# A change to a kernel

A Trainium2 kernel in Tile for eight cores. Each change is traced through the code before it is run; then its result is given, and at the end why.

## The inputs

From the reference program:

~~~python
kernel_name = 'mk_macaron_d1_jaxref_r8_d34b66'
~~~

The reference program's inputs, by name, type and shape, before any split over the cores:

~~~text
L0_attn_hidden_states: bfloat16 [1, 2048, 512]
L0_attn_Wq: bfloat16 [4096, 512]
L0_attn_Wk: bfloat16 [1024, 512]
L0_attn_Wv: bfloat16 [1024, 512]
L0_attn_Wo: bfloat16 [512, 4096]
L0_attn_Wg: bfloat16 [4096, 512]
L0_attn_Win: bfloat16 [32, 512]
L0_attn_dt_bias: bfloat16 [32]
L0_attn_A_log_bias: bfloat16 [32]
L0_attn_gnorm_w: bfloat16 [128]
L0_ffn_router_weight: bfloat16 [64, 512]
L0_ffn_router_bias: bfloat16 [64]
L0_ffn_expert_bias: bfloat16 [64, 512]
~~~

## The kernel

This version passes the check below.

~~~python
import numpy as np
import ml_dtypes
import concourse.bass as bass
import concourse.tile as tile
from concourse import mybir
BF = mybir.dt.bfloat16
F32 = mybir.dt.float32
ACT = mybir.ActivationFunctionType
ALU = mybir.AluOpType
PSUM = bass.MemoryType.PSUM
DRAM = bass.MemoryType.DRAM
GROUPS = [list(range(8))]
CORES = ("core_a", "core_b", "hbm")
P = 128
HID = 512
L = 2048
NCH = 16
NH = 4
def input_shard_spec():
    return {
        "L0_attn_Wq": (CORES, None),
        "L0_attn_Wk": (CORES, None),
        "L0_attn_Wv": (CORES, None),
        "L0_attn_Wg": (CORES, None),
        "L0_attn_Win": (CORES, None),
        "L0_attn_dt_bias": (CORES,),
        "L0_attn_A_log_bias": (CORES,),
        "L0_attn_Wo": (None, CORES),
    }
def _tables():
    inv = 1.0 / 10000.0 ** (np.arange(0, P, 2, dtype=np.float32) / P)
    ang = np.arange(L, dtype=np.float32)[None, :] * inv.astype(np.float32)[:, None]
    cos = np.concatenate([np.cos(ang), np.cos(ang)], 0)
    sin = np.concatenate([-np.sin(ang), np.sin(ang)], 0)
    idx = np.arange(P)
    b16 = lambda a: np.ascontiguousarray(a.astype(ml_dtypes.bfloat16))
    sel = np.zeros((P, 8, P), np.float32)
    for n in range(8):
        for s in range(8):
            for t in range(16):
                sel[s * 16 + t, n, n * 16 + t] = 1.0
    return dict(
        cs=b16(np.stack([cos, sin], 1)),
        ident=b16(np.eye(P)),
        ident32=np.eye(P, dtype=np.float32),
        ones=b16(np.full((P, P), 1.0 / P)),
        sel=b16(sel),
        tri=(idx[:, None] <= idx[None, :]).astype(np.float32),
        one32=np.ones((P, P), np.float32),
        mask=np.where(idx[None, :] >= idx[:, None], 0.0, -1e30).astype(np.float32),
    )
def kernel(tc: tile.TileContext, ins: dict, outs: list) -> None:
    from contextlib import ExitStack
    nc = tc.nc
    out = outs[0]
    x_d = ins["L0_attn_hidden_states"]
    with ExitStack() as es:
        const = es.enter_context(tc.tile_pool(name="const", bufs=1))
        big = es.enter_context(tc.tile_pool(name="big", bufs=1))
        work = es.enter_context(tc.tile_pool(name="work", bufs=2))
        small = es.enter_context(tc.tile_pool(name="small", bufs=4))
        psum = es.enter_context(tc.tile_pool(name="psum", bufs=1, space=PSUM))
        dram = es.enter_context(tc.tile_pool(name="dram", bufs=1, space=DRAM))
        def pst(tag, bufs, shape=(P, 512), dt=F32):
            return psum.tile(list(shape), dt, name="ps_" + tag, tag=tag, bufs=bufs)
        ET = mybir.EngineType
        es.enter_context(
            tc.manual_schedule(engines={ET.Activation, ET.PE, ET.DVE, ET.Pool, ET.SP})
        )
        nc.scalar.preload_act_table_set("natural_log_exp_and_others")
        pid = nc.sync.partition_id()
        xv = x_d.rearrange("o (a n r t) h -> (o r) a n t h", a=2, n=8, r=8, t=16)
        xb = []
        for a in range(2):
            t = big.tile([P, HID], BF, name=f"xb{a}", tag="vw", bufs=7)
            nc.sync.dma_start(
                out=t[:],
                in_=xv[bass.ds(pid, 1), a].rearrange("o n t h -> (o n) t h"),
            )
            xb.append(t)
        tab = _tables()
        def load_const(name, dt, q):
            arr = tab[name]
            d = nc.inline_tensor(arr, name=f"c_{name}")
            t = const.tile(list(arr.shape), dt, name=name)
            q.dma_start(out=t[:], in_=d[:])
            return t
        def load_in(name, shape, src, q=nc.sync):
            t = const.tile(shape, BF, name=name)
            q.dma_start(out=t[:], in_=src)
            return t
        def load_w(key, rows):
            nt = rows // P
            tag = {"Wq": "ktok", "Wg": "vtok", "Wo": "gate", "Wv": "vw", "Wk": "vw"}[key]
            t = big.tile([P, nt, HID], BF, name="raw_" + key, tag=tag, bufs={"gate": 4, "vw": 7}.get(tag, 1))
            nc.sync.dma_start(
                out=t[:], in_=ins["L0_attn_" + key].rearrange("(a p) h -> p a h", p=P)
            )
            return t
        ident = load_const("ident", BF, nc.gpsimd)
        rw = load_in("rw", [64, HID], ins["L0_ffn_router_weight"][:, :], nc.scalar)
        rbB = load_in("rbB", [P, 64], ins["L0_ffn_router_bias"][:].partition_broadcast(P))
        eb = load_in("eb", [64, HID], ins["L0_ffn_expert_bias"][:, :])
        wv = load_w("Wv", 128)
        win = load_in("raw_Win", [NH, HID], ins["L0_attn_Win"][:, :])
        wk = load_w("Wk", 128)
        wq = load_w("Wq", 512)
        wg = load_w("Wg", 512)
        gw = load_in("gw", [P, 1], ins["L0_attn_gnorm_w"][:].unsqueeze(1))
        alog = load_in("alog", [P, NH], ins["L0_attn_A_log_bias"][:].partition_broadcast(P))
        dtb = load_in("dtb", [P, NH], ins["L0_attn_dt_bias"][:].partition_broadcast(P))
        wo = load_w("Wo", 512)
        tri = load_const("tri", F32, nc.gpsimd)
        one32 = load_const("one32", F32, nc.gpsimd)
        ident32 = load_const("ident32", F32, nc.gpsimd)
        ones = load_const("ones", BF, nc.gpsimd)
        mask = load_const("mask", F32, nc.gpsimd)
        cs_t = load_const("cs", BF, nc.sync)
        sel = load_const("sel", BF, nc.sync)
        eps = const.tile([P, 1], F32, name="eps")
        nc.vector.memset(eps[:], 1e-5)
        sl = lambda i: slice(i * P, (i + 1) * P)
        rot = [0]
        def alt(shape=(P, 512), dt=F32):
            tags = [("y", 2), ("s", 1), ("c", 1), ("ss", 1), ("y", 2), ("o", 1)]
            t = tags[rot[0] % 6]
            rot[0] += 1
            return pst(t[0], t[1], shape, dt)
        rwT = const.tile([P, 4, 64], BF, name="rwT")
        rwT32 = const.tile([P, 4, 64], F32, name="rwT32")
        nws = const.tile([P, 64], F32, name="nws")
        neg1 = const.tile([P, P], BF, name="neg1")
        nc.vector.memset(neg1[:], -1.0)
        def w_r():
            pt = alt((P, 4, 64), BF)
            for kt in range(4):
                nc.tensor.transpose(pt[:, kt, :], rw[:, sl(kt)], ident[:64, :64])
            nc.scalar.copy(rwT[:], pt[:])
        def w_r2():
            pn = alt((P, 64))
            for kt in range(4):
                nc.tensor.matmul(
                    pn[:], neg1[:], rwT[:, kt, :], start=kt == 0, stop=kt == 3
                )
            nc.scalar.copy(nws[:], pn[:])
        def ln_stats(src, n=P):
            st = small.tile([P, 6], F32, name="st", tag="st")
            nc.vector.bn_stats(st[:n], src)
            mv = small.tile([P, 2], F32, name="mv", tag="mv")
            nc.vector.bn_aggr(mv[:n], st[:n])
            yield 0
            rs = small.tile([P, 1], F32, name="rs", tag="rs")
            nc.scalar.activation(rs[:n], mv[:n, 1:2], ACT.Ln, bias=eps[:n])
            nc.scalar.activation(rs[:n], rs[:n], ACT.Exp, scale=-0.5)
            return mv, rs
        def normed_T(src, mv, rs, dst, n=P):
            h = work.tile([P, HID], BF, name="h", tag="h")
            nc.vector.tensor_scalar(
                h[:n], src, mv[:n, 0:1], rs[:n], op0=ALU.subtract, op1=ALU.mult
            )
            yield 0
            p = pst("proj", 2, (P, 4, P), BF)
            for kt in range(4):
                nc.tensor.transpose(p[:, kt, :n], h[:n, sl(kt)], ident[:n, :n])
            (nc.scalar.copy if n == P else nc.vector.tensor_copy)(dst, p[:, :, :n])
        def ffn_steps(src, dst, n=P, ps=None):
            lo = src.dtype == BF
            pj = ps or (lambda shape=(P, 512), dt=F32: pst("proj", 2, shape, dt))
            p = alt((P, 4, P), BF) if lo else pj((P, 4, P))
            idt = ident if lo else ident32
            for kt in range(4):
                nc.tensor.transpose(p[:, kt, :n], src[:, sl(kt)], idt[:n, :n])
            xT = work.tile([P, 4, P], BF if lo else F32, name="xT", tag="xT" if lo else "x2T", bufs=2 if lo else 1)
            nc.scalar.copy(xT[:, :, :n], p[:, :, :n])
            yield 0
            mv, rs = yield from ln_stats(src, n)
            if ps:
                xc = work.tile([P, HID], F32, name="xc", tag="lt", bufs=1)
                nc.vector.tensor_scalar(xc[:n], src, mv[:n, 0:1], None, op0=ALU.subtract)
            yield 0
            pl = (alt if lo else pj)((P, 64))
            wt = rwT if lo else rwT32
            for kt in range(4):
                nc.tensor.matmul(
                    pl[:n], xT[:, kt, :n], wt[:, kt, :], start=kt == 0, stop=kt == 3
                )
            yield 1
            lg = small.tile([P, 64], F32, name="lg", tag="lg", bufs=2)
            nc.vector.scalar_tensor_tensor(
                lg[:n], nws[:n], mv[:n, 0:1], pl[:n], op0=ALU.mult, op1=ALU.add
            )
            nc.vector.scalar_tensor_tensor(
                lg[:n], lg[:n], rs[:n], rbB[:n], op0=ALU.mult, op1=ALU.add
            )
            m8 = small.tile([P, 8], F32, name="m8", tag="m8")
            nc.vector.max(m8[:n], lg[:n])
            nm = small.tile([P, 1], F32, name="nm", tag="nm")
            nc.vector.tensor_scalar(nm[:n], m8[:n, 0:1], -1.0, None, op0=ALU.mult)
            ex = small.tile([P, 64], F32, name="ex", tag="ex", bufs=2)
            z = small.tile([P, 1], F32, name="z", tag="z")
            nc.scalar.activation(ex[:n], lg[:n], ACT.Exp, bias=nm[:n], accum_out=z[:n])
            yield 1
            w = small.tile([P, 64], BF, name="w", tag="w")
            ws = small.tile([P, 1], F32, name="ws", tag="ws")
            nc.vector.scalar_tensor_tensor(
                w[:n], lg[:n], m8[:n, 7:8], ex[:n], op0=ALU.is_ge, op1=ALU.mult,
                accum_out=ws[:n],
            )
            pw = pj((64, P), BF)
            nc.tensor.transpose(pw[:, :n], w[:n], ident[:n, :n])
            s2 = small.tile([P, 1], F32, name="s2", tag="s2")
            nc.vector.tensor_scalar(z[:n], z[:n], 2.0, None, op0=ALU.mult)
            nc.vector.reciprocal(s2[:n], z[:n])
            u = small.tile([P, 1], F32, name="u", tag="u")
            nc.vector.scalar_tensor_tensor(
                u[:n], ws[:n], s2[:n], rs[:n], op0=ALU.mult, op1=ALU.mult
            )
            yield 0
            wT = small.tile([64, P], BF, name="wT", tag="wT")
            nc.vector.tensor_copy(wT[:, :n], pw[:, :n])
            yield 0
            pm = pj()
            nc.tensor.matmul(pm[:n], wT[:, :n], eb[:], start=True, stop=True)
            t = work.tile([P, HID], F32, name="t", tag="fft", bufs=2)
            if not ps:
                c = small.tile([P, 1], F32, name="c", tag="c")
                nc.vector.tensor_scalar(
                    c[:n], mv[:n, 0:1], u[:n], -1.0, op0=ALU.mult, op1=ALU.mult
                )
                nc.vector.tensor_scalar(u[:n], u[:n], 1.0, None, op0=ALU.add)
                nc.vector.tensor_scalar(
                    t[:n], src, u[:n], c[:n], op0=ALU.mult, op1=ALU.add
                )
            else:
                yield 0
                nc.vector.scalar_tensor_tensor(
                    t[:n], xc[:n], u[:n], src, op0=ALU.mult, op1=ALU.add
                )
            yield 1
            nc.vector.scalar_tensor_tensor(
                dst, pm[:n], s2[:n], t[:n], op0=ALU.mult, op1=ALU.add
            )
        def exchange(cc, k, dst, src, pattern, repeat):
            kw = dict(repeat=pattern) if repeat else dict(rearrange=pattern)
            inc = cc.remote_dma_broadcast_einops(dst, src, remote_sem=cc.sems[k], **kw)
            cc.wait_inc(cc.sems[k], inc, acquire=[dst])
        evs = [big.tile([P, 8, 4, P], BF, name=f"ev{a}", tag=f"ev{a}") for a in range(2)]
        every = [big.tile([P, 4, 8, P], BF, name=f"hc{a}", tag=f"hc{a}") for a in range(2)]
        x1 = [big.tile([P, HID], F32, name=f"x1_{a}") for a in range(2)]
        x1c = big.tile([64, HID], F32, name="x1c")
        cc1 = es.enter_context(ExitStack())
        ccg = cc1.enter_context(
            tc.collective(replica_groups=GROUPS, shared_outs=[e[:] for e in evs], sems=2)
        )
        def pre(a):
            t = x1[a]
            yield from ffn_steps(xb[a][:], t[:])
            mv, rs = yield from ln_stats(t[:])
            yield 1
            hn = work.tile([P, 4, P], BF, name="hn", tag="hn")
            yield from normed_T(t[:], mv, rs, hn[:])
            exchange(ccg, a, evs[a][:], hn[:], "R p k f -> S p R k f", True)
            yield 1
        def wT4(dst, srcs, scale=None):
            p = alt((P, 4, P), BF)
            for i, s in enumerate(srcs):
                nc.tensor.transpose(p[:, i, :], s, ident[:])
            if scale is None:
                nc.scalar.copy(dst, p[:])
            else:
                nc.scalar.activation(dst, p[:], ACT.Copy, scale=scale)
        wvT = const.tile([P, 4, 132], BF, name="wvT")
        wkT = const.tile([P, 4, P], BF, name="wkT")
        wgT = const.tile([P, NH, 4, P], BF, name="wgT")
        wqT = const.tile([P, NH, 4, P], BF, name="wqT")
        woT = const.tile([P, NH, HID], BF, name="woT")
        gw32 = const.tile([P, 1], F32, name="gw32")
        nA = const.tile([P, NH], F32, name="nA")
        def w_v():
            wT4(wvT[:, :, 0:P], [wv[:, 0, sl(k)] for k in range(4)])
            pw_ = alt((P, 4, NH), BF)
            for kt in range(4):
                nc.tensor.transpose(pw_[:, kt, :], win[:, sl(kt)], ident[:NH, :NH])
            nc.scalar.copy(wvT[:, :, P : P + NH], pw_[:])
        def w_k():
            wT4(wkT[:], [wk[:, 0, sl(k)] for k in range(4)])
        def w_g(h):
            wT4(wgT[:, h], [wg[:, h, sl(k)] for k in range(4)])
        def w_q(h):
            wT4(wqT[:, h], [wq[:, h, sl(k)] for k in range(4)])
        def w_o(h):
            wT4(
                woT[:, h, :].rearrange("p (a b) -> p a b", a=4),
                [wo[:, k, sl(h)] for k in range(4)],
                gw32[:],
            )
        def hcopy(a):
            for kt in range(4):
                nc.vector.tensor_copy(
                    every[a][:, kt].rearrange("p n (r t) -> p n r t", r=8),
                    evs[a][:, :, kt, :].rearrange("p r (n t) -> p n r t", n=8),
                )
        recv = [big.tile([P, 8, HID], BF, name=f"recv{a}") for a in range(2)]
        gate, qT, qe, vw, dec = {}, {}, {}, {}, {}
        ktok = big.tile([P, NCH, P], BF, name="ktok", tag="ktok")
        vtok = big.tile([P, NCH, P], BF, name="vtok", tag="vtok")
        bcol = big.tile([P, NCH, NH], F32, name="bcol")
        cdec = big.tile([P, NCH, NH], F32, name="cdec")
        wcol = big.tile([P, NCH, NH], F32, name="wcol")
        def grp(g, kt):
            n0 = (g % 2) * 64
            return evs[g // 2][:, :, kt, n0 : n0 + 64].rearrange(
                "p r (n t) -> p n r t", n=4
            )
        zt = small.tile([P, NCH, NH], F32, name="zt", tag="zt", bufs=1)
        def v_dt(n2):
            p = alt((P, 2, 256))
            c0 = n2 * 2
            for j in range(2):
                for kt in range(4):
                    nc.tensor.matmul(
                        p[:, j, 0:132],
                        every[c0 // 8][:, kt, c0 % 8 + j, :],
                        wvT[:, kt, :],
                        start=kt == 0,
                        stop=kt == 3,
                    )
            nc.scalar.copy(vtok[:, c0 : c0 + 2, :], p[:, :, 0:P])
            nc.vector.tensor_tensor(
                zt[:, c0 : c0 + 2, :],
                p[:, :, P : P + NH],
                dtb[:].unsqueeze(1).broadcast_to([P, 2, NH]),
                op=ALU.add,
            )
        def dt_chain():
            W = NCH * NH
            s32 = lambda nm: small.tile([P, NCH, NH], F32, name=nm, tag=nm, bufs=1)
            fl = lambda t: t[:].rearrange("p a b -> p (a b)")
            na = s32("na")
            nc.vector.scalar_tensor_tensor(
                na[:], zt[:], -1.0, zt[:], op0=ALU.mult, op1=ALU.min
            )
            nc.scalar.activation(na[:], na[:], ACT.Exp)
            nc.scalar.activation(na[:], na[:], ACT.Ln, bias=1.0)
            dt = s32("dt")
            nc.vector.scalar_tensor_tensor(
                dt[:], zt[:], 0.0, na[:], op0=ALU.max, op1=ALU.add
            )
            g = s32("g")
            nc.vector.tensor_tensor(
                g[:], dt[:], nA[:].unsqueeze(1).broadcast_to([P, NCH, NH]), op=ALU.mult
            )
            nc.vector.tensor_scalar(dt[:], dt[:], 1e-18, None, op0=ALU.max)
            yield
            pg = alt((P, 2, W))
            nc.tensor.matmul(pg[:, 0, :], tri[:], fl(g), start=True, stop=True)
            nc.tensor.matmul(pg[:, 1, :], one32[:], fl(g), start=True, stop=True)
            Gc = s32("Gc")
            nc.vector.tensor_copy(fl(Gc), pg[:, 0, :])
            nc.scalar.activation(dt[:], dt[:], ACT.Ln)
            nc.scalar.activation(fl(cdec), pg[:, 1, :], ACT.Exp)
            yield
            pr = alt((W, P))
            nc.tensor.transpose(pr[:], fl(Gc), ident32[:])
            grow = small.tile([W, P], F32, name="grow", tag="grow", bufs=1)
            nc.vector.tensor_copy(grow[:], pr[:])
            erow = small.tile([W, P], BF, name="erow", tag="erow", bufs=1)
            nc.scalar.activation(erow[:], pr[:], ACT.Exp)
            nc.gpsimd.dma_start(out=gd[:], in_=grow[:])
            nc.gpsimd.dma_start(out=ed[:], in_=erow[:])
            nc.vector.tensor_tensor(bcol[:], dt[:], Gc[:], op=ALU.subtract)
            wl = s32("wl")
            nc.vector.tensor_tensor(fl(wl), pg[:, 1, :], fl(bcol), op=ALU.add)
            nc.scalar.activation(wcol[:], wl[:], ACT.Exp)
        gd = dram.tile([NCH * NH, P], F32, name="gd")
        ed = dram.tile([NCH * NH, P], BF, name="ed")
        def fetch(pair, which, store, q=nc.sync):
            if pair >= NCH // 2:
                return
            src = (gd, ed)[which]
            rs = slice(pair * 8, pair * 8 + 8)
            t = work.tile(
                [P, 8 * P], (F32, BF)[which], name=("Gb", "eGb")[which], tag=("Gb", "eGb")[which]
            )
            q.dma_start(
                out=t[:], in_=src[rs, :].rearrange("a b -> (a b)").partition_broadcast(P)
            )
            store[pair] = t[:].rearrange("p (n h i) -> p n h i", n=2, h=NH)
        def gate_mm(g, h):
            if g not in gate:
                gate[g] = big.tile([P, NH, 512], BF, name="gate", tag="gate", bufs=4)
            p = alt()
            for kt in range(4):
                nc.tensor.matmul(
                    p[:], wgT[:, h, kt, :], grp(g, kt), start=kt == 0, stop=kt == 3
                )
            return g, h, p
        def gate_act(g, h, p):
            nc.scalar.activation(gate[g][:, h, :], p[:], ACT.Silu)
        def gate_unit(g, h):
            gate_act(*gate_mm(g, h))
        def qk_unit(g, h, early=False):
            if g not in qT:
                qT[g] = big.tile([P, NH + 1, 512], BF, name="qT", tag="qT", bufs=3)
            raw = work.tile([P, 512], BF, name="raw", tag="raw", bufs=4)
            sw = work.tile([P, 512], BF, name="sw", tag="sw", bufs=4)
            p = alt() if early else pst("proj", 2)
            for kt in range(4):
                w = wkT[:, kt, :] if h == 4 else wqT[:, h, kt, :]
                nc.tensor.matmul(p[:], w, grp(g, kt), start=kt == 0, stop=kt == 3)
            nc.scalar.copy(raw[:], p[:])
            nc.sync.dma_start(out=sw[0:64], in_=raw[64:128])
            nc.sync.dma_start(out=sw[64:128], in_=raw[0:64])
            return g, h, raw, sw
        def rope(unit):
            g, h, raw, sw = unit
            gs = slice(g * 512, (g + 1) * 512)
            nc.vector.tensor_tensor(raw[:], raw[:], cs_t[:, 0, gs], op=ALU.mult)
            nc.vector.tensor_tensor(sw[:], sw[:], cs_t[:, 1, gs], op=ALU.mult)
            nc.vector.tensor_tensor(qT[g][:, h, :], raw[:], sw[:], op=ALU.add)
        def k_transpose(g):
            p = pst("proj", 2, (P, 4, P), BF)
            for j in range(4):
                nc.tensor.transpose(p[:, j, :], qT[g][:, NH, sl(j)], ident[:])
            nc.vector.tensor_copy(ktok[:, g * 4 : g * 4 + 4, :], p[:])
        Gbs, eGbs, gms = {}, {}, {}
        def p_gm(c):
            if c >= NCH:
                return
            gm = work.tile([P, NH, P], F32, name="gm", tag="gm")
            nc.gpsimd.tensor_tensor(
                gm[:],
                Gbs[c // 2][:, c % 2],
                mask[:].unsqueeze(1).broadcast_to([P, NH, P]),
                op=ALU.add,
            )
            gms[c] = gm
        def a_dec(c):
            if c >= NCH:
                return
            gm = gms.pop(c)
            dec[c] = big.tile([P, NH, P], BF, name="dec", tag="dec", bufs=5)
            for h in range(NH):
                nc.scalar.activation(
                    dec[c][:, h, :], gm[:, h, :], ACT.Exp, bias=bcol[:, c, h : h + 1]
                )
        def p_vw(c):
            if c >= NCH - 1:
                return
            vw[c] = big.tile([P, NH, P], BF, name="vw", tag="vw", bufs=7)
            nc.gpsimd.tensor_tensor(
                vw[c][:],
                vtok[:, c, :].unsqueeze(1).broadcast_to([P, NH, P]),
                wcol[:, c, :].unsqueeze(2).broadcast_to([P, NH, P]),
                op=ALU.mult,
            )
        def p_qe(c):
            if c >= NCH:
                return
            if c > 0:
                qe[c] = big.tile([P, NH, P], BF, name="qe", tag="qe", bufs=3)
                nc.vector.tensor_tensor(
                    qe[c][:],
                    qT[c // 4][:, 0:NH, sl(c % 4)],
                    eGbs[c // 2][:, c % 2],
                    op=ALU.mult,
                )
        state = {}
        def t_scores(c):
            if c >= NCH:
                return
            cs = sl(c % 4)
            qt = qT[c // 4]
            ps = pst("s", 1, (P, NH, P))
            nc.tensor.matmul(ps[:], qt[:, NH, cs], qt[:, 0:NH, cs], start=True, stop=True)
            state["s", c] = ps
        def v_sd(c):
            if c >= NCH:
                return
            sd = work.tile([P, NH, P], BF, name="sd", tag="sd")
            nc.vector.tensor_tensor(sd[:], state.pop(("s", c))[:], dec[c][:], op=ALU.mult)
            state["sd", c] = sd
        def t_y(c):
            py = pst("y", 2, (P, NH, P))
            nc.tensor.matmul(
                py[:], vtok[:, c, :], state.pop(("sd", c))[:], start=True, stop=c == 0
            )
            if c > 0:
                sb = state["S"]
                for h in range(NH):
                    nc.tensor.matmul(
                        py[:, h, :], sb[:, h, :], qe[c][:, h, :], start=False, stop=h == NH - 1
                    )
            state["py", c] = py
        def t_cs(c):
            if c >= NCH - 1:
                return
            pc = pst("c", 1, (P, NH, P))
            nc.tensor.matmul(pc[:], ktok[:, c, :], vw[c][:], start=True, stop=True)
            state["pc"] = pc
        def p_S(c):
            if c >= NCH - 1 or c == 0:
                return
            tmp = work.tile([P, NH, P], F32, name="tmp", tag="tmp", bufs=1)
            nc.gpsimd.tensor_tensor(
                tmp[:],
                state["S"][:],
                cdec[:, c, :].unsqueeze(2).broadcast_to([P, NH, P]),
                op=ALU.mult,
            )
            state["tmp"] = tmp
        def v_S(c):
            if c >= NCH - 1:
                return
            pc = state.pop("pc")
            sb = work.tile([P, NH, P], BF, name="sb", tag="sb")
            if c == 0:
                nc.vector.tensor_copy(sb[:], pc[:])
            else:
                nc.vector.tensor_tensor(sb[:], pc[:], state.pop("tmp")[:], op=ALU.add)
            state["S"] = sb
        def a_sq(c):
            sq = work.tile([P, NH, P], BF, name="sq", tag="sq")
            nc.scalar.activation(sq[:], state["py", c][:], ACT.Square)
            state["sq", c] = sq
        def v_yg(c):
            yg = work.tile([P, NH, P], BF, name="yg", tag="yg", bufs=3)
            nc.vector.tensor_tensor(
                yg[:], state.pop(("py", c))[:], gate[c // 4][:, :, sl(c % 4)], op=ALU.mult
            )
            state["yg", c] = yg
        def t_ss(c):
            pss = pst("ss", 1, (P, NH, P))
            nc.tensor.matmul(
                pss[:], ones[:], state.pop(("sq", c))[:], start=True, stop=True
            )
            state["ss", c] = pss
        def a_rr(c):
            lt = work.tile([P, NH, P], F32, name="lt", tag="lt", bufs=1)
            nc.scalar.activation(lt[:], state.pop(("ss", c))[:], ACT.Ln, bias=eps[:])
            rr = work.tile([P, NH, P], BF, name="rr", tag="rr")
            nc.scalar.activation(rr[:], lt[:], ACT.Exp, scale=-0.5)
            state["rr", c] = rr
        def v_yn(c):
            if c < 0:
                return
            yg = state["yg", c]
            nc.vector.tensor_tensor(yg[:], yg[:], state.pop(("rr", c))[:], op=ALU.mult)
        def t_o(c):
            if c < 0:
                return
            yg = state.pop(("yg", c))
            po = pst("o", 1)
            for h in range(NH):
                nc.tensor.matmul(
                    po[:], yg[:, h, :], woT[:, h, :], start=h == 0, stop=h == NH - 1
                )
            state["po", c] = po
        def a_ob(c):
            if c < 0:
                return
            if c % 2 == 0:
                state["o"] = work.tile([P, 2, HID], BF, name="ob", tag="ob")
            nc.scalar.copy(state["o"][:, c % 2, :], state.pop(("po", c))[:])
        def send(c, lone=False):
            if c < 0 or (c % 2 == 0 and not lone):
                return
            n = c % 8
            lo = n if lone else n - 1
            exchange(
                cc,
                c - 7 if lone else c // 2,
                recv[c // 8][:, lo : n + 1, :],
                state["o"][:, lo % 2 : n % 2 + 1, :],
                "R (S t) c f -> S (R t) c f",
                False,
            )
        ov = out.rearrange("o (a n r t) h -> (o a) n t r h", a=2, n=8, r=8, t=16)
        def finish_steps(a, n0, n1, res, k, ps=None):
            np_ = (n1 - n0) * 16
            pa = (ps or (lambda: pst("proj", 2)))()
            for n in range(n0, n1):
                nc.tensor.matmul(
                    pa[:np_],
                    sel[:, n - n0, :np_],
                    recv[a][:, n, :],
                    start=n == n0,
                    stop=n == n1 - 1,
                )
                if n % 2:
                    yield 0
            x2 = work.tile([P, HID], F32, name="x2", tag="x2", bufs=2)
            nc.vector.tensor_tensor(x2[:np_], pa[:np_], res, op=ALU.add)
            yield 1
            ob = work.tile([P, HID], BF, name="fo", tag="fo", bufs=2)
            yield from ffn_steps(x2[:np_], ob[:np_], np_, ps)
            yield 0
            exchange(cc, 9 + k, fin[a][n0 * 16 : n1 * 16], ob[:np_], "R p f -> S p R f", True)
            yield 1
            for n in range(n0, n1):
                q = nc.scalar if k == 2 and n % 2 else nc.sync
                q.dma_start(out=ov[a, n], in_=fin[a][n * 16 : (n + 1) * 16])
            yield 1
        pend = []
        def U(g, h):
            pend.append(qk_unit(g, h, True))
        def R():
            rope(pend.pop(0))
        gates = [(g, h) for g in range(4) for h in range(NH)]
        def ng(n=1):
            for _ in range(n):
                gate_unit(*gates.pop(0))
        G_ = dict(A=pre(0), B=pre(1))
        W_ = dict(r=w_r, n=w_r2, v=w_v, k=w_k)
        for w_ in """
            A1 A2 A3 r n A4 B1 B2 B3 A5 A6 v A7 A8 k q0 A9 q1 B4 A10 A11 A12 B5
            q2 B6 B7 q3 g0 B8 g1 B9 g2 g3 B10 U4 B11 B12 h U0
        """.split():
            if w_[0] in "AB":
                next(G_[w_[0]], None)
            elif w_[0] == "q":
                w_q(int(w_[1]))
            elif w_[0] == "g":
                w_g(int(w_[1]))
            elif w_[0] == "U":
                U(0, int(w_[1]))
            elif w_[0] == "h":
                hcopy(0)
            else:
                W_[w_]()
        nc.vector.tensor_copy(rwT32[:], rwT[:])
        nc.sync.dma_start(out=x1c[:], in_=x1[1][64:128])
        nc.vector.tensor_copy(gw32[:], gw[:])
        nc.scalar.activation(nA[:], alog[:], ACT.Exp)
        nc.vector.tensor_scalar(nA[:], nA[:], -1.0, None, op0=ALU.mult)
        cc1.close()
        for n2 in range(4):
            v_dt(n2)
        U(0, 1)
        U(0, 2)
        hcopy(1)
        R()
        for n2 in range(4, 8):
            v_dt(n2)
        fin = [
            big.tile([P, 8, HID], BF, name=f"fin{a}", tag=f"hc{a}") for a in range(2)
        ]
        cc = es.enter_context(
            tc.collective(
                replica_groups=GROUPS,
                shared_outs=[t[:] for t in recv + fin],
                sems=12,
            )
        )
        va = dt_chain()
        next(va)
        U(0, 3)
        next(va)
        R()
        U(1, 4)
        list(va)
        R()
        U(1, 0)
        R()
        fetch(0, 0, Gbs, nc.gpsimd)
        fetch(0, 1, eGbs, nc.gpsimd)
        U(1, 1)
        R()
        U(1, 2)
        R()
        U(1, 3)
        R()
        w_o(0)
        w_o(1)
        p_gm(0)
        p_gm(1)
        k_transpose(0)
        U(2, 4)
        R()
        w_o(2)
        w_o(3)
        R()
        G = [gate_mm(*gates.pop(0))]
        a_dec(0)
        G.append(gate_mm(*gates.pop(0)))
        a_dec(1)
        fetch(1, 0, Gbs)
        fetch(1, 1, eGbs)
        G.append(gate_mm(*gates.pop(0)))
        G.append(gate_mm(*gates.pop(0)))
        for g_ in G:
            gate_act(*g_)
        while pend:
            R()
        p_qe(0)
        p_qe(1)
        p_vw(0)
        p_vw(1)
        p_gm(2)
        p_gm(3)
        ng(1)
        fetch(2, 0, Gbs)
        fetch(2, 1, eGbs)
        k_transpose(1)
        ng(9)
        for c in range(2, 6):
            p_vw(c)
        t_scores(0)
        v_sd(0)
        ng(2)
        nc.scalar.preload_act_table_set("natural_log_exp_and_others")
        U(2, 0)
        a_dec(2)
        U(2, 1)
        units = [(2, 2), (2, 3)] + [(3, h) for h in (4, 0, 1, 2, 3)]
        fa = finish_steps(0, 0, 8, x1[0][:], 0)
        fa_at = {(8, 0): 1, (8, 1): 1, (9, 1): 1, (10, 1): 2, (11, 0): 1, (11, 1): 2,
                 (12, 0): 1, (12, 1): 1, (13, 0): 1, (13, 1): 2, (14, 0): 2, (14, 1): 1}
        def fa_step(c, i):
            for _ in range(fa_at.get((c, i), 0)):
                next(fa)
        done_k = [2]
        for c in range(NCH):
            t_y(c)
            t_scores(c + 1)
            t_cs(c)
            t_o(c - 2)
            p_S(c)
            a_sq(c)
            a_dec(c + 3)
            v_sd(c + 1)
            v_S(c)
            v_yn(c - 1)
            fa_step(c, 0)
            if c == 15:
                next(fb)
            t_ss(c)
            a_ob(c - 2)
            a_rr(c)
            v_yg(c)
            if pend:
                u = pend.pop(0)
                rope(u)
                if u[1] == 4:
                    done_k.append(u[0])
            if units and c in (0, 1, 3, 4, 5, 6, 8):
                pend.append(qk_unit(*units.pop(0)))
            if done_k and c % 4 == 2:
                k_transpose(done_k.pop(0))
            p_qe(c + 2)
            p_vw(c + 6)
            p_gm(c + 4)
            send(c - 2)
            if c % 2 == 0:
                if c:
                    fetch(c // 2 + 2, 1, eGbs)
                fetch(c // 2 + 3, 0, Gbs)
            fa_step(c, 1)
            if c == 14:
                fb = finish_steps(1, 0, 4, x1[1][0:64], 1)
                next(fb)
                next(fb)
                next(fb)
            if c == 15:
                next(fb)
                next(fb)
        ptags = [0]
        def palt(shape=(P, 512), dt=F32):
            t = [("s", 1), ("y", 2), ("c", 1), ("y", 2), ("ss", 1)][ptags[0] % 5]
            ptags[0] += 1
            return pst(t[0], t[1], shape, dt)
        fc = finish_steps(1, 4, 8, x1c[:], 2, palt)
        c = NCH
        def o1(): t_o(c - 2)
        def o2(): t_o(c - 1)
        def yn(): v_yn(c - 1)
        def b1():
            a_ob(c - 2)
            send(c - 2, True)
        def b2():
            a_ob(c - 1)
            send(c - 1, True)
        ev_ = dict(o=o1, p=o2, y=yn, b=b1, d=b2)
        for w_ in """
            o B7 y b B8 p B9 d C1 B10 B11 B12 B13 C2 C3 C4 C5 C6 C7 C8 C9 B14 C10 C11 C12 C13 C14 C15
        """.split():
            if w_[0] == "B":
                next(fb)
            elif w_[0] == "C":
                next(fc)
            elif w_ == "A":
                list(fa)
            else:
                ev_[w_]()
        list(fb)
        list(fc)
~~~

## The check

Each version is built for the chip and then run in the instruction-level simulator with its race detector on. The run must end, and the outputs must be finite and agree with the reference within bounds. A version can fail by a data race, a semaphore race, a deadlock, NaN or inf, wrong values, a read of memory that it has not written, or a refusal by the build. The simulator fills memory that was never written with NaN and refuses most reads of bytes that still belong to an earlier tile. Tile gives a tile its slot at its first write; tiles of one tag take their slots in the order in which the code first writes them, while other ready work may be reordered; a deadlock over slots is found when the kernel is built.

## Change 1, to the kernel above

~~~diff
--- before.py
+++ after.py
@@ -247,7 +247,6 @@
         evs = [big.tile([P, 8, 4, P], BF, name=f"ev{a}", tag=f"ev{a}") for a in range(2)]
         every = [big.tile([P, 4, 8, P], BF, name=f"hc{a}", tag=f"hc{a}") for a in range(2)]
         x1 = [big.tile([P, HID], F32, name=f"x1_{a}") for a in range(2)]
-        x1c = big.tile([64, HID], F32, name="x1c")
         cc1 = es.enter_context(ExitStack())
         ccg = cc1.enter_context(
             tc.collective(replica_groups=GROUPS, shared_outs=[e[:] for e in evs], sems=2)
@@ -386,19 +385,21 @@
                 out=t[:], in_=src[rs, :].rearrange("a b -> (a b)").partition_broadcast(P)
             )
             store[pair] = t[:].rearrange("p (n h i) -> p n h i", n=2, h=NH)
-        def gate_mm(g, h):
+        def gate_mm(g, h, early=True):
             if g not in gate:
                 gate[g] = big.tile([P, NH, 512], BF, name="gate", tag="gate", bufs=4)
-            p = alt()
+            p = alt() if early else pst("proj", 2)
             for kt in range(4):
                 nc.tensor.matmul(
                     p[:], wgT[:, h, kt, :], grp(g, kt), start=kt == 0, stop=kt == 3
                 )
-            return g, h, p
-        def gate_act(g, h, p):
-            nc.scalar.activation(gate[g][:, h, :], p[:], ACT.Silu)
+            sg = work.tile([P, 512], BF, name="sg", tag="sg")
+            nc.scalar.activation(sg[:], p[:], ACT.Sigmoid)
+            return g, h, p, sg
+        def gate_mul(g, h, p, sg):
+            nc.vector.tensor_tensor(gate[g][:, h, :], p[:], sg[:], op=ALU.mult)
         def gate_unit(g, h):
-            gate_act(*gate_mm(g, h))
+            gate_mul(*gate_mm(g, h))
         def qk_unit(g, h, early=False):
             if g not in qT:
                 qT[g] = big.tile([P, NH + 1, 512], BF, name="qT", tag="qT", bufs=3)
@@ -605,7 +606,8 @@
         def U(g, h):
             pend.append(qk_unit(g, h, True))
         def R():
-            rope(pend.pop(0))
+            if pend:
+                rope(pend.pop(0))
         gates = [(g, h) for g in range(4) for h in range(NH)]
         def ng(n=1):
             for _ in range(n):
@@ -629,7 +631,6 @@
             else:
                 W_[w_]()
         nc.vector.tensor_copy(rwT32[:], rwT[:])
-        nc.sync.dma_start(out=x1c[:], in_=x1[1][64:128])
         nc.vector.tensor_copy(gw32[:], gw[:])
         nc.scalar.activation(nA[:], alog[:], ACT.Exp)
         nc.vector.tensor_scalar(nA[:], nA[:], -1.0, None, op0=ALU.mult)
@@ -670,49 +671,55 @@
         R()
         U(1, 3)
         R()
+        p_gm(0)
+        p_gm(1)
         w_o(0)
         w_o(1)
-        p_gm(0)
-        p_gm(1)
         k_transpose(0)
         U(2, 4)
         R()
         w_o(2)
         w_o(3)
-        R()
-        G = [gate_mm(*gates.pop(0))]
-        a_dec(0)
-        G.append(gate_mm(*gates.pop(0)))
-        a_dec(1)
+        U(2, 0)
+        R()
+        ng(1)
+        R()
         fetch(1, 0, Gbs)
         fetch(1, 1, eGbs)
-        G.append(gate_mm(*gates.pop(0)))
-        G.append(gate_mm(*gates.pop(0)))
-        for g_ in G:
-            gate_act(*g_)
-        while pend:
-            R()
+        a_dec(0)
+        ng(2)
+        a_dec(1)
+        R()
+        ng(1)
+        p_gm(2)
         p_qe(0)
         p_qe(1)
+        R()
+        p_gm(3)
+        fetch(2, 0, Gbs)
+        fetch(2, 1, eGbs)
         p_vw(0)
         p_vw(1)
-        p_gm(2)
-        p_gm(3)
         ng(1)
-        fetch(2, 0, Gbs)
-        fetch(2, 1, eGbs)
+        R()
         k_transpose(1)
-        ng(9)
-        for c in range(2, 6):
-            p_vw(c)
+        ng(1)
+        a_dec(2)
+        p_gm(4)
+        p_vw(2)
+        ng(2)
+        a_dec(3)
+        p_gm(5)
+        p_vw(3)
+        fetch(3, 0, Gbs)
+        ng(2)
+        a_dec(4)
+        p_vw(4)
+        p_vw(5)
         t_scores(0)
         v_sd(0)
         ng(2)
-        nc.scalar.preload_act_table_set("natural_log_exp_and_others")
-        U(2, 0)
-        a_dec(2)
-        U(2, 1)
-        units = [(2, 2), (2, 3)] + [(3, h) for h in (4, 0, 1, 2, 3)]
+        units = [(2, 1), (2, 2), (2, 3)] + [(3, h) for h in (4, 0, 1, 2, 3)] + gates
         fa = finish_steps(0, 0, 8, x1[0][:], 0)
         fa_at = {(8, 0): 1, (8, 1): 1, (9, 1): 1, (10, 1): 2, (11, 0): 1, (11, 1): 2,
                  (12, 0): 1, (12, 1): 1, (13, 0): 1, (13, 1): 2, (14, 0): 2, (14, 1): 1}
@@ -727,7 +734,7 @@
             t_o(c - 2)
             p_S(c)
             a_sq(c)
-            a_dec(c + 3)
+            a_dec(c + 5)
             v_sd(c + 1)
             v_S(c)
             v_yn(c - 1)
@@ -740,21 +747,28 @@
             v_yg(c)
             if pend:
                 u = pend.pop(0)
-                rope(u)
-                if u[1] == 4:
-                    done_k.append(u[0])
-            if units and c in (0, 1, 3, 4, 5, 6, 8):
-                pend.append(qk_unit(*units.pop(0)))
+                if u[0] == "g":
+                    gate_mul(*u[1:])
+                else:
+                    rope(u)
+                    if u[1] == 4:
+                        done_k.append(u[0])
+            if units:
+                u = units.pop(0)
+                if c < 8:
+                    pend.append(qk_unit(*u))
+                else:
+                    pend.append(("g",) + gate_mm(*u, False))
             if done_k and c % 4 == 2:
                 k_transpose(done_k.pop(0))
             p_qe(c + 2)
             p_vw(c + 6)
-            p_gm(c + 4)
+            p_gm(c + 6)
             send(c - 2)
             if c % 2 == 0:
                 if c:
                     fetch(c // 2 + 2, 1, eGbs)
-                fetch(c // 2 + 3, 0, Gbs)
+                fetch(c // 2 + 4, 0, Gbs)
             fa_step(c, 1)
             if c == 14:
                 fb = finish_steps(1, 0, 4, x1[1][0:64], 1)
@@ -764,12 +778,14 @@
             if c == 15:
                 next(fb)
                 next(fb)
+        x1c = work.tile([P, HID], F32, name='x1c', tag='tmp', bufs=1)
+        nc.sync.dma_start(out=x1c[:64], in_=x1[1][64:128])
         ptags = [0]
         def palt(shape=(P, 512), dt=F32):
             t = [("s", 1), ("y", 2), ("c", 1), ("y", 2), ("ss", 1)][ptags[0] % 5]
             ptags[0] += 1
             return pst(t[0], t[1], shape, dt)
-        fc = finish_steps(1, 4, 8, x1c[:], 2, palt)
+        fc = finish_steps(1, 4, 8, x1c[:64], 2, palt)
         c = NCH
         def o1(): t_o(c - 2)
         def o2(): t_o(c - 1)
~~~

### Trace

1. The hunks, in order.
 - `x1c` leaves pool `big` ([64, 512] F32, 2 KiB per partition).
 - `gate_mm` gains `early`, so its PSUM comes from `alt()` or from tag "proj". A Sigmoid into new tile `sg` (work, 2 × 1 KiB) replaces Silu, and `gate_mul` on VectorE writes `gate[g][:, h, :]`.
 - `R()` becomes a no-op when `pend` is empty.
 - The early `x1c` DMA goes.
 - The prologue is reordered: `p_gm`, `a_dec` up to 4, `fetch(3, 0, Gbs)`, 12 gate units, `U(2, 0)`; the second table preload and `U(2, 1)` go. `units` becomes 3 + 5 + remaining `gates`.
 - The loop uses `a_dec(c + 5)`, `p_gm(c + 6)`, `fetch(c // 2 + 4, 0, Gbs)`, and carries gate units through `pend`.
 - `x1c` returns after the loop under work tag "tmp", sliced `[:64]`.

2. `x1c`. Tag "tmp" has one slot of [P, 4, 128] F32, 2 KiB, equal to [P, 512] F32. The last `tmp` is written by `p_S(14)` and read by `v_S(14)`, both before the loop ends. The new tile's first write is the DMA after the loop; its source `x1[1]` was finished in the first phase. The first reader is the `fc` residual add, rows 0:64. Rows written and rows read match.

3. Operand legality of the gate. Sigmoid reads PSUM F32 and writes bf16 in SBUF. `tensor_tensor(gate[g][:, h, :], p[:], sg[:], op=ALU.mult)` takes one PSUM input and one SBUF input, which VectorE permits: the Trainium skill's PSUM page limits it to one tensor input from PSUM. x·sigmoid(x) is the same function as Silu. The removed preload concerns table choice only; that skill says a load is put before each activation that needs one. Space: `sg` adds 2 KiB and `x1c` returns 2 KiB.

4. `pend` in the prologue. After `U(1, 3); R()` it holds (1,1), (1,2), (1,3). `U(2, 4)` makes four, `R()` ropes (1,1), and `U(2, 0)` makes four again. Tags "raw" and "sw" have bufs=4, so they fit. The following `R()` calls rope (1,2), (1,3), (2,4), (2,0); the last `R()` before `k_transpose(1)` finds nothing. `pend` is empty at loop entry. (2,4) is roped, so `done_k = [2]` is sound at c=2.

5. Decay chain. "gm" has 2 slots. Order: gm 0, 1; dec 0, 1; gm 2, 3; dec 2; gm 4; dec 3; gm 5; dec 4. At most two are live. At c=0 `a_dec(5)` pops gm 5, then `p_gm(6)` reads `Gbs[3]`, fetched in the prologue. Tag "dec" has 5 slots: dec 5 at c=0 needs dec 0 free, and `v_sd(0)` ran before the loop. At c=7, dec 12 needs dec 7, read by `v_sd(7)` at c=6. At c=10, dec 15 needs dec 10, read at c=9. No cycle.

6. "Gb", 2 slots. Pair 2 replaces pair 0 after `p_gm(1)`; pair 3 replaces pair 1 after `p_gm(3)`; at c=0 pair 4 replaces pair 2 after `p_gm(5)`. At c=2, `p_gm(8)` reads pair 4, then `fetch(5, 0)` replaces pair 3, last read by `p_gm(7)` at c=1. "eGb": `fetch(2, 1)` now follows `p_qe(1)`, the last reader of pair 0. These hold.

7. Gate units done before the loop: 1+2+1+1+1+2+2+2 = 12, so groups 0, 1, 2 are complete and `gates` holds (3,0) to (3,3). `units` is then (2,1), (2,2), (2,3), (3,4), (3,0), (3,1), (3,2), (3,3) followed by the four gates: 12 entries, one per trip, c=0 to 11. The test `c < 8` splits them exactly: eight `qk_unit`, four gates.

8. Rope timing. Unit issued at c is roped at c+1. (2,3) is roped at c=3, (3,4) at c=4, (3,3) at c=8. `p_qe(8)` is at c=6 and `p_qe(12)` at c=10; `t_scores(12)` at c=11. `qT[3]` takes `qT[0]`'s slot at c=4; the last read of `qT[0]` is `t_scores(3)` at c=2. `k_transpose(3)` falls at c=6. All in time.

9. "proj", 2 slots, with `fa`. At c=8 `fa` holds `pa` and gate (3,0) the other slot. `gate_mul` at c=9 comes before the next `gate_mm`. `pa` is freed at (10,1); `p` at (11,0) sits beside gate (3,2); `pl` at (12,0) beside gate (3,3), which is multiplied later in c=12. Two suffice, with no wait cycle.

10. Does group 3's gate arrive before its reader? Gates are issued at c=8, 9, 10, 11 and multiplied one trip later: `gate_mul(3,0)` at c=9, (3,1) at c=10, (3,2) at c=11, (3,3) at c=12. The reader is `v_yg(12)`, which reads `gate[c // 4][:, :, sl(c % 4)]`, that is `gate[3][:, 0:4, 0:128]`, all four heads. In the loop body `v_yg(c)` stands before `if pend:`. So at c=12 `v_yg(12)` is written before `gate_mul(3,3)`, and `gate[3][:, 3, :]` has no writer yet.

11. Could dependency tracking close it? The read comes first in program order, so the only edge between the two is write-after-read: the multiply waits for the read. Both are VectorE instructions and DVE is in the `manual_schedule` set. Nothing gives `v_yg(12)` the missing head.

12. What do those bytes hold? Tag "gate" has 4 slots: `raw_Wo`, then gates 0, 1, 2. `gate[3]` is first written at c=9 and must reuse a slot of an earlier tile of the tag. Head 3, 1 KiB per partition, therefore still belongs to that earlier tile, and the simulator refuses such a read. If it were let through, chunk 12's head 3 would be wrong instead.

13. Weighing. Slots, table, `x1c` and the decay pipeline close, and no build deadlock appears. The one fault is certain on every schedule: the gate pipeline is one trip late at chunk 12. The forecast is a refused read in `v_yg(12)` of bytes of `gate[3]` that its own tile has not written.

Verdict before the run: it reads memory that it has not written, or goes out of bounds (chance of passing: 4 in 100).

### Result

The version read memory that it had not written, or went out of bounds.

~~~text
concourse.bass_interp.WorkerFailure: Worker process crashed during simulation: 1 (exit code 1), 2 (exit code 1), 3 (exit code 1), 4 (exit code 1), 5 (exit code 1), 6 (exit code 1), 7 (exit code 1), 8 (exit code 1)
Worker 1 raised RuntimeError: Attempt to read data for sbuf tensor gate_1415 (id: 296) accessed memory that's potentially conflicting with
- raw_Wo_144 (line 95, id: 20)
(The other workers' errors are in this exception's `raised`, and on stderr.)
~~~

## Trying a fix

Steps 10 to 12 of the trace found this fault. In the message, `gate_1415` is `gate[3]`, read by `v_yg(12)` before `gate_mul(3,3)`, and `raw_Wo_144` is the earlier tile of tag "gate" that still owns head 3's bytes.

~~~diff
--- before.py
+++ after.py
@@ -745,5 +745,4 @@
             a_ob(c - 2)
             a_rr(c)
-            v_yg(c)
             if pend:
                 u = pend.pop(0)
@@ -754,4 +753,5 @@
                     if u[1] == 4:
                         done_k.append(u[0])
+            v_yg(c)
             if units:
                 u = units.pop(0)
~~~

At c=12 `gate_mul(3,3)` now precedes `v_yg(12)`, so all four heads of `gate[3]` are written. Every popped unit was issued one trip earlier and waits for nothing of `v_yg(c)`, so no cycle arises; tag "y" keeps its two slots and no space is added. What remains is a fault after chunk 12 that the stopped run hid, in the late `x1c` copy or the output values; the slots there count out. Chance of passing: 90 in 100.

The patched version passed the check.

The pass confirms that `gate_mul(3,3)` before `v_yg(12)` cures the fault, and shows no second one; the patched version was not run on a chip. The change is kept whole. Given up is the earlier place of `v_yg(c)`: on VectorE it now follows `rope` or `gate_mul` in trips 1 to 12, though only chunk 12 needs it. A thirteenth gate unit before the loop is another place to mend, not run.

## Why change 1 failed

The deciding rule is the one under "The check": a tile takes its slot at its first write, and most reads of bytes in it that still belong to an earlier tile are refused, this one among them. A write placed after the read in program order can only wait for it, not supply it.

Before the change these lines were protected by count: the prologue ran 4+1+9+2 = 16 gate units, so all four groups were complete before the loop. By the code, a chip running the failing version would gate head 3 of chunk 12 with stale `Wo` values (not run).

The trace in hindsight. The forecast before the change's run was right. Step 10 decided it, with step 7's count of 12 prologue gates and one `units` entry per trip; step 12 carried it to the refused read. The result settles which earlier tile held the slot, which step 12 left open: it was `raw_Wo`. That the failing version was built and reached the simulator shows no deadlock over slots, as steps 5, 6, 8 and 9 argue; because the error stopped the run, the failing run alone does not confirm the trips after chunk 12 or the output values; the pass of the patched version, which moves only `v_yg(c)` behind the `if pend:` block, is consistent with these steps.

To carry over. When work done before a loop is spread over its trips with a one-trip delay, compute the trip of the last write and of the first read of the same bytes. A write in a later trip than the read is the fault; when they are the same trip, compare their order inside the body.
